# A change to a kernel

A Trainium2 kernel in raw Bass. Each change is traced through the code before it is run; then its result is given, and at the end why.

## The inputs

The reference program's inputs, by name, type and shape:

~~~text
x: float32 [128, 32, 128]
cond_2048: float32 [128, 256]
L0_cond_W_in: float32 [512, 128]
L0_cond_W_conv: float32 [256, 1, 4]
L0_cond_b_conv: float32 [256]
L0_cond_ln_g: float32 [256]
L0_cond_ln_b: float32 [256]
L0_cond_W_xproj: float32 [48, 256]
L0_cond_W_dt: float32 [16, 16]
L0_cond_b_dt: float32 [16]
L0_cond_A_log: float32 [16]
L0_cond_D: float32 [256]
L0_cond_W_out: float32 [128, 256]
L0_ffn_Wqkv: float32 [6, 128, 3072]
L0_ffn_q_scale: float32 [6, 64]
L0_ffn_k_scale: float32 [6, 64]
L0_ffn_Wo: float32 [6, 1024, 128]
L0_ffn_ln_g: float32 [6, 128]
L0_ffn_ln_b: float32 [6, 128]
L0_ffn_W1: float32 [6, 128, 682]
L0_ffn_b1: float32 [6, 682]
L0_ffn_W2: float32 [6, 341, 128]
L0_ffn_b2: float32 [6, 128]
~~~

## The kernel

This version passes the check below. Parts that the changes do not touch are left out, as marked.

~~~python
from contextlib import ExitStack
import numpy as np
import concourse.bass as bass
from concourse import mybir
F32 = mybir.dt.float32
BF16 = mybir.dt.bfloat16
F32R = mybir.dt.float32r
ALU = mybir.AluOpType
ACT = mybir.ActivationFunctionType
AX = mybir.AxisListType
P = 128
B, S, DM = 128, 32, 128
# ... lines 13 to 16 left out
DEPTH, HEADS, DH = 6, 16, 64
INNER = HEADS * DH
HID = 341
QK_SCALE = 8.0
TOKENS = B * S
TILE_B = P // S
GT = 4
GTOK = GT * P
TILES = TOKENS // P
GROUPS = TILES // GT
NG = DEPTH * GROUPS
NT = NG * GT
HP = HEADS // 2
HBLK = [(0, 128), (128, 128), (256, HID - 256)]
LN_EPS = 1e-5
NORM_SHIFT = 20
NEG = -1e30
ROT_OPS = 6
FFN_DMAS = 10
EXP_LN = "natural_log_exp_and_others"
def wait_for(eng, sem, count):
    if isinstance(count, int) and count <= 0:
        return
    eng.wait_ge(sem, count)
def cond_block(nc, d, res):
    with ExitStack() as ctx:
        def sb(name, shape, dt=F32):
            return ctx.enter_context(nc.sbuf_tensor(name, shape, dt))
        def pb(name, shape):
            return ctx.enter_context(nc.psum_tensor(name, shape, F32))
        def sem(name):
            return ctx.enter_context(nc.semaphore(name))
        ident = sb("c_ident", [P, P])
# ... lines 50 to 105 left out
        ln_done = sem("c_ln_done")
# ... lines 107 to 233 left out
                def square(b, k):
                    act.wait_ge(shifted, b + 1)
                    wait_for(act, sums_done, b - 1)
                    act.activation(sqs[:, k, :, :], xn[:, bass.ds(b * NB, NB), :], ACT.Square).then_inc(sq_done, 1)
# ... lines 238 to 317 left out
        scan_phase(nc, ctx, sb, sem, pb, dict(ident=ident, xn=xn, gate=gate, nrm=nrm, neg_a=neg_a, proj_w=proj_w,
                                              woutT=woutT, bdt=bdt, dskip=dskip, ptr=ptr, pproj=pgate, res=res, u=u))
def scan_phase(nc, ctx, sb, sem, pb, a):
    ident, xn, gate, nrm, neg_a = a["ident"], a["xn"], a["gate"], a["nrm"], a["neg_a"]
    proj_w, woutT, bdt, dskip, ptr, pproj, res, u = (a[k] for k in "proj_w woutT bdt dskip ptr pproj res u".split())
# ... lines 323 to 335 left out
    py = [pb(f"s_py{k}", [P, 512]) for k in range(2)]
# ... lines 337 to 345 left out
    zT_done, zT_copied, out_done, res_written, zeroed = (sem(n) for n in (
        "s_zT_done", "s_zT_copied", "s_out_done", "s_res_written", "s_zeroed"))
    at = lambda buf, t: buf[:, bass.ds(t, 1), :].rearrange("p o c -> p (o c)")
    live = lambda t: not isinstance(t, int) or 0 <= t < S
# ... lines 350 to 357 left out
    with nc.Block() as block:
        @block.tensor
        def _(pe):
# ... lines 361 to 366 left out
            def project(t):
                pe.wait_ge(xT_copied, t + 1)
                wait_for(pe, proj_read, 2 * t)
                wait_for(pe, dt_pre, t)
                for f in range(2):
                    last = pe.matmul(pproj[:, 0:NPROJ], xnT[:, f, :], proj_w[:, f, :], start=(f == 0), stop=(f == 1))
                last.then_inc(proj_done, 1)
# ... lines 374 to 387 left out
            def output(t):
                pe.wait_ge(zT_copied, t + 1)
                wait_for(pe, res_written, t)
                for f in range(2):
                    last = pe.matmul(pout[:, 0:P], woutT[:, f, :], zT[:, f, :], start=(f == 0), stop=(f == 1))
# ... lines 393 to 464 left out
        def _(dve):
            def project(t, k):
                dve.wait_ge(proj_done, t + 1)
                wait_for(dve, u_ready, DS * (t - 1))
                dve.tensor_scalar(bd[:, k, :], pproj[:, 0:DS], nrm[:, bass.ds(t, 1)], None, ALU.mult)\
                    .then_inc(proj_read, 1)
                wait_for(dve, cdiag_ready, t - 1)
                dve.tensor_copy(cm[:, k, :], pproj[:, DS:2 * DS]).then_inc(proj_read, 1)
                wait_for(dve, dt_tanh, t)
                dve.tensor_tensor(dtp[:], pproj[:, 2 * DS:NPROJ], bdt[:], ALU.add).then_inc(dt_pre, 1)
# ... lines 475 to 507 left out
            dve.memset(h[:, 1, :, :], 0.0).then_inc(zeroed, 1)
            dve.wait_ge(zeroed, 1)
            turns(dve, turn)
def stack(nc, d, res):
    with ExitStack() as ctx:
        def sb(name, shape, dt=F32):
            return ctx.enter_context(nc.sbuf_tensor(name, shape, dt))
        def pb(name, shape):
            return ctx.enter_context(nc.psum_tensor(name, shape, F32))
        def sem(name):
            return ctx.enter_context(nc.semaphore(name))
        ident = sb("ident_sb", [P, P])
        ident_b = sb("ident_b", [P, P], BF16)
        center = sb("center_sb", [P, P])
        mean = sb("mean_sb", [P, P])
        mask_f = sb("mask_f", [P, HEADS * S])
        mask_b = sb("mask_b", [P, HEADS * S], BF16)
# ... lines 525 to 530 stand in the diff
        wo = sb("wo", [P, HP, DM])
        w1 = sb("w1", [DM, 2 * HID])
        w2 = sb("w2", [P, 3, DM])
        b1 = sb("b1", [P, 2, 3])
# ... lines 535 to 547 stand in the diff
        v = sb("v", [P, GT, INNER])
        top = sb("top", [P, HEADS])
        sm = sb("sm", [P, HEADS * S])
        pr = sb("pr", [P, HEADS * S])
        den = sb("den", [P, HEADS])
        rden = sb("rden", [P, HEADS])
        pT = sb("pT", [P, HEADS, P])
        oT = sb("oT", [P, 2, HP, GT, P])
        fs = sb("fs", [DM, GTOK])
        fc = sb("fc", [DM, GTOK])
        fsq = sb("fsq", [DM, GTOK])
        frs = sb("frs", [DM, GTOK])
        fn = sb("fn", [DM, GTOK])
        gt = sb("gt", [P, 3, GTOK])
        pa = [pb(f"pa{k}", [P, INNER]) for k in range(2)]
        px = pb("px", [P, INNER])
        ps = pb("ps", [P, HEADS * S])
# ... lines 565 to 573 stand in the diff
        heads = lambda ap: ap.rearrange("p (h e) -> p h e", e=DH)
        halves = lambda ap: ap.rearrange("p (h f e) -> p h f e", f=2, e=DH // 2)
        keys = lambda ap: ap.rearrange("p (h j) -> p h j", j=S)
        over = lambda ap, n: ap.unsqueeze(2).to_broadcast([P, ap.shape[1], n])
        per_head = lambda ap: ap.unsqueeze(1).to_broadcast([P, HEADS, ap.shape[1]])
        def late(copy, dst, src):
            dst = dst.rearrange("p (b t) -> p b t", t=S)
            src = src.rearrange("p (b t) -> p b t", t=S)
            return copy(dst[:, :, 1:S], src[:, :, 0:S - 1])
        def group_steps(eng, body, new_layer):
            new_layer(0)
            body(0)
            body(1)
            with eng.Fori(2, GROUPS) as i:
                body(i)
            with eng.Fori(1, DEPTH) as l:
                new_layer(l)
                with eng.Fori(0, GROUPS) as g:
                    body(l * GROUPS + g)
            body(NG)
            body(NG + 1)
        class Live:
            def __init__(self, i, j):
                k = i if isinstance(i, int) else 2
                n = k * GT + j
                last = NG if isinstance(i, int) else NG + 9
                nt = last * GT
                self.qkv = n < nt
                self.score = 1 <= n <= nt
# ... lines 603 to 608 stand in the diff
                for dst, name in ((ident, "ident"), (center, "center"), (mean, "mean"), (mask_f, "mask")):
                    sp.dma_start(dst[:], d[name]).then_inc(s["const_loaded"], 16)
                sp.dma_start(rot_const[:].rearrange("p a e -> p (a e)"), d["rot"]).then_inc(s["const_loaded"], 16)
                def of(name, l):
                    ap = d[name][bass.ds(l, 1)]
                    return ap.rearrange("o a b -> (o a) b") if len(ap.shape) == 3 else ap
                def load_qkv(l):
                    sp.dma_start(w_raw[:], of("Wqkv", l)).then_inc(s["wqkv_loaded"], 16)
                def load_scales(l):
                    for c, name in enumerate(("q_scale", "k_scale")):
                        sp.dma_start(qk_scale[:, c, :], of(name, l).to_broadcast([P, DH]))\
# ... lines 620 to 622 left out
                def load_ffn(l):
                    sp.dma_start(w1[:], of("W1", l)).then_inc(s["ffn_loaded"], 16)
# ... lines 625 to 629 left out
                    for c in range(2):
                        at = c * HID
# ... lines 632 to 635 left out
                    for c, name in enumerate(("ffn_ln_g", "ffn_ln_b", "b2")):
                        sp.dma_start(ln_par[:, c:c + 1], of(name, l).rearrange("o p -> p o"))\
                            .then_inc(s["ffn_loaded"], 16)
# ... lines 639 to 641 left out
                load_ffn(0)
                def next_layer(l):
                    sp.wait_ge(s["wo_done"], l * GROUPS)
                    load_wo(l)
                    sp.wait_ge(s["res_ready"], l * GROUPS + GROUPS)
                    load_ffn(l)
                with sp.Fori(1, DEPTH) as l:
                    sp.wait_ge(s["w_lo_ready"], 3 * l)
                    load_qkv(l)
                    sp.wait_ge(s["rot_ready"], ROT_OPS * l)
                    load_scales(l)
# ... lines 653 to 684 stand in the diff
                            rows = slice(b * S, (b + 1) * S)
                            last = pe.matmul(ps[rows, hp * 2 * S:(hp + 1) * 2 * S], qT[:, hp, rows],
                                             kT[:, hp, b, :, :].rearrange("p h j -> p (h j)"), start=False, stop=True,
                                             skip_group_check=True)
                    last.then_inc(s["scores_done"], 1)
                def weigh_values(n, j, scored):
                    pe.wait_ge(s["pT_done"], TILE_B * (n + 1))
                    pe.wait_ge(s["v_out"], n + 1)
                    if scored:
                        pe.wait_ge(s["tk_out"], 2 * (n + 2))
                    else:
                        pe.wait_ge(s["pv_out"], n)
                    for h in range(HEADS):
                        at = (h % 2) * DH
                        last = pe.matmul(px[at:at + DH, (h // 2) * P:(h // 2 + 1) * P],
                                         v[:, (j - 2) % GT, h * DH:(h + 1) * DH], pT[:, h, :], start=True, stop=True,
                                         skip_group_check=True)
                    last.then_inc(s["pv_done"], 1)
                def project_out(g, lo, hi):
                    if lo == 0:
                        pe.wait_ge(s["pv_out"], GT * (g + 1))
                        pe.wait_ge(s["wo_loaded"], (g // GROUPS + 1) * 16)
                        wait_for(pe, s["res_ready"], g + GROUPS)
                    for hp in range(lo, hi):
                        heads_out = oT[:, bass.ds(g % 2, 1), hp, :, :].rearrange("p o t n -> p (o t n)")
                        last = pe.matmul(pg[:], wo[:, hp, :], heads_out,
                                         start=(hp == 0), stop=(hp == HP - 1))
                    if hi == HP:
                        last.then_inc(s["wo_done"], 1)
                def subtract_mean(g):
                    pe.wait_ge(s["fs_ready"], 2 * (g + 1))
                    pe.wait_ge(s["res_attn"], g + 1)
                    pe.matmul(pg[:], center[:], fs[:], start=True, stop=True).then_inc(s["center_done"], 1)
                def variance(g):
                    pe.wait_ge(s["fsq_ready"], g + 1)
                    pe.matmul(pg[:], mean[:], fsq[:], start=True, stop=True).then_inc(s["var_done"], 1)
                def gate_block(g, k):
                    if k == 0:
                        pe.wait_ge(s["fn_ready"], g + 1)
                        pe.wait_ge(s["ffn_loaded"], (g // GROUPS + 1) * FFN_DMAS * 16)
                    else:
                        pe.wait_ge(s["gate_out"], 3 * g + k)
                    at, m = HBLK[k]
                    pe.matmul(pg[0:m, :], w1[:, HID + at:HID + at + m], fn[:], start=True, stop=True)\
                        .then_inc(s["gate_done"], 1)
                def a_block(g, k):
                    if k == 0:
                        pe.wait_ge(s["gate_out"], 3 * g + 3)
                    else:
                        pe.wait_ge(s["h_ready"], 3 * g + k)
                    at, m = HBLK[k]
                    pe.matmul(pg[0:m, :], w1[:, at:at + m], fn[:], start=True, stop=True).then_inc(s["a_done"], 1)
                def down(g):
                    pe.wait_ge(s["h_ready"], 3 * g + 3)
                    for k, (at, m) in enumerate(HBLK):
                        last = pe.matmul(pg[:], w2[0:m, k, :], gt[0:m, k, :], start=(k == 0), stop=(k == 2))
                    last.then_inc(s["w2_done"], 1)
# ... lines 742 to 816 stand in the diff
                        act.wait_ge(s["v_full"], l * TILES)
                    for c in range(3):
                        at = slice(c * INNER, (c + 1) * INNER)
                        act.copy(w_hi[:, at], w_raw[:, at]).then_inc(s["w_hi_ready"], 1)
                def body(i):
# ... lines 822 to 877 stand in the diff
                            if j == 2 and (not isinstance(g, int) or g >= 2):
# ... lines 879 to 908 stand in the diff
                        dve.wait_ge(s["w_hi_ready"], 3 * l + c + 1)
                        dve.tensor_tensor(w_lo[:, at], w_raw[:, at], w_hi[:, at].bitcast(F32), ALU.subtract)\
                            .then_inc(s["w_lo_ready"], 1)
                def turn_probs(n, lo, hi):
                    dve.wait_ge(s["probs_done"], n + 1)
                    wait_for(dve, s["pv_done"], n)
                    for b in range(lo, hi):
                        rows = slice(b * S, (b + 1) * S)
                        dve.transpose(pT[rows, :, rows], pr[rows, :]).then_inc(s["pT_done"], 1)
                def gated(g, k):
                    m = HBLK[k][1]
                    if k == 0:
                        dve.wait_ge(s["gelu_done"], g + 1)
                    dve.wait_ge(s["a_done"], 3 * g + k + 1)
                    dve.scalar_tensor_tensor(gt[0:m, k, :], pg[0:m, :], b1[0:m, 0, k:k + 1], gt[0:m, k, :],
                                             ALU.add, ALU.mult).then_inc(s["h_ready"], 1)
                def body(i):
# ... lines 926 to 962 stand in the diff
                            dve.wait_ge(s["top_done"], n)
                            wait_for(dve, s["exp_done"], n - 1)
# ... lines 965 to 977 stand in the diff
                            r = res[:, bass.ds((i - 2) % GROUPS * GTOK, GTOK)]
                            dve.scalar_tensor_tensor(r, pg[:], ln_par[:, 2:3], r, ALU.add, ALU.add)\
# ... lines 980 to 985 stand in the diff
                dve.tensor_copy(mask_b[:], mask_f[:]).then_inc(s["mask_ready"], 1)
                dve.memset(top[:], 0.0).then_inc(s["res_ready"], GROUPS)
# ... lines 988 to 1021 stand in the diff
                            .then_inc(s["rot_ready"], 1)
                        for f in range(2):
                            to, frm = slice(f * DH // 2, (f + 1) * DH // 2), slice((1 - f) * DH // 2, (2 - f) * DH // 2)
                            pool.tensor_tensor(rot[:, 2 * c + 1, to], rot_const[:, 2 * c + 1, to], sc[:, frm], ALU.mult)\
                                .then_inc(s["rot_ready"], 1)
                def body(i):
# ... lines 1028 to 1051 stand in the diff
def add_input(nc, d, res):
    with ExitStack() as ctx:
        def sb(name, shape):
            return ctx.enter_context(nc.sbuf_tensor(name, shape, F32))
        def sem(name):
            return ctx.enter_context(nc.semaphore(name))
        ident = sb("o_ident", [P, P])
        x_in = sb("o_x", [P, GROUPS, GT, DM])
        out = sb("o_out", [P, GROUPS, GT, DM])
        pt = [ctx.enter_context(nc.psum_tensor(f"o_pt{k}", [P, GTOK], F32)) for k in range(2)]
        ident_loaded, turned, added, stored = sem("o_loaded"), sem("o_turned"), sem("o_added"), sem("o_stored")
        x_loaded = [sem(f"o_x_loaded{g}") for g in range(GROUPS)]
        view = lambda ap: ap.rearrange("b t m -> (b t) m").rearrange("(g k p) m -> g p k m", k=GT, p=P)
        x_v, out_v = view(d["x"]), view(d["out"])
        with nc.Block() as block:
# ... lines 1067 to 1076 left out
            def _(pe):
                pe.wait_ge(ident_loaded, 16)
                for g in range(GROUPS):
                    wait_for(pe, added, g - 1)
                    for c in range(GT):
                        at = g * GTOK + c * P
                        last = pe.transpose(pt[g % 2][:, c * P:(c + 1) * P], res[:, at:at + P], ident[:])
# ... lines 1084 to 1091 left out
def build(nc, d):
    with ExitStack() as ctx:
        ctx.enter_context(nc.allow_non_contiguous_dma(reason="small parameters laid out as columns"))
        res = ctx.enter_context(nc.sbuf_tensor("res", [DM, TOKENS], F32))
# ... lines 1096 to 1106 left out
def _shape_constants():
# ... lines 1108 to 1112 left out
    half = np.arange(0, DH, 2, dtype=f)
# ... lines 1114 to 1116 left out
    scale = ((half + f(0.4 * DH)) / f(1.4 * DH))[None, :] ** ((t - f(S // 2)) / f(S // 2))[:, None]
    cos, sin = np.cos(freqs), np.sin(freqs)
    row = lambda a, b: np.concatenate([a, b], -1)
    rot = np.concatenate([row(cos * scale, cos * scale), row(-sin * scale, sin * scale),
                          row(cos / scale, cos / scale), row(-sin / scale, sin / scale)], -1)
    rot = np.tile(rot, (P // S, 1))
# ... lines 1123 to 1137 left out
~~~

## The check

Each version is built for the chip and then run in the instruction-level simulator with its race detector on. The run must end, and the outputs must be finite and agree with the reference within bounds. A version can fail by a data race, a semaphore race, a deadlock, NaN or inf, wrong values, a read of memory that it has not written, or a refusal by the build. The simulator fills memory that was never written with NaN and refuses most reads of bytes that still belong to an earlier tile.

## Change 1, to the kernel above

~~~diff
--- before.py
+++ after.py
@@ -525,6 +525,7 @@
         rot_const = sb("rot_const", [P, 4, DH])
         eps_c = sb("eps_c", [P, 1])
         norm_c = sb("norm_c", [P, 1])
+        floor_c = sb("floor_c", [P, 2])
         w_raw = sb("w_raw", [DM, 3 * INNER])
         w_hi = sb("w_hi", [DM, 3 * INNER], F32R)
         w_lo = sb("w_lo", [DM, 3 * INNER], F32R)
@@ -535,13 +536,14 @@
         ln_par = sb("ln_par", [DM, 3])
         qk_scale = sb("qk_scale", [P, 2, DH])
         rot = sb("rot", [P, 4, DH])
-        xs_hi = sb("xs_hi", [DM, 2, P], F32R)
-        xs_lo = sb("xs_lo", [DM, 2, P], F32R)
+        xs_hi = sb("xs_hi", [DM, GTOK], F32R)
+        xs_lo = sb("xs_lo", [DM, GTOK], F32R)
         sq = sb("sq", [P, INNER])
         ss = sb("ss", [P, 2, HEADS])
+        over_floor = sb("over_floor", [P, 2, HEADS])
         ln_ss = sb("ln_ss", [P, 2, HEADS])
-        qk_n = sb("qk_n", [P, 2, INNER])
-        qk_r = sb("qk_r", [P, 2, INNER])
+        inv = sb("inv", [P, 2, 2, HEADS])
+        qk_r = sb("qk_r", [P, 2, 2, INNER])
         qk_t = sb("qk_t", [P, 2, INNER])
         qT = sb("qT", [P, HP, P])
         kT = sb("kT", [P, HP, TILE_B, 2, S])
@@ -565,9 +567,9 @@
         pg = pb("pg", [P, GTOK])
         names = """const_loaded mask_ready zeroed wqkv_loaded wo_loaded ffn_loaded
             qk_scale_loaded rot_ready w_hi_ready w_lo_ready xs_hi_ready xs_ready q_full k_full v_full
-            sq_q sq_k sum_q sum_k clamp_q clamp_k ln_q ln_k inv_q inv_k
-            norm_q norm_k cos_q cos_k sin_q sin_k rot_q rot_k tq_done tq_out tk_done tk_out v_out
-            scores_done top_done sub_done exp_done den_done rden_done probs_done pT_done pv_done pv_out
+            sq_q sq_k sum_q sum_k floored ln_done inv_ready
+            cos_q cos_k sin_q sin_k rot_q rot_k norm_k tq_done tq_out tk_done tk_out v_out
+            scores_done top_done sub_done scaled exp_done den_done rden_done probs_done pT_done pv_done pv_out
             wo_done res_attn fs_ready center_done fc_ready fsq_ready var_done fln_done frs_ready fn_mul fn_ready
             gate_done gate_out gelu_done a_done h_ready w2_done res_ready""".split()
         s = {n: sem(n) for n in names}
@@ -603,6 +605,8 @@
                 self.pv = 2 <= n <= nt + 1
                 self.prev = 1 <= k <= last
                 self.prev2 = 2 <= k <= last + 1
+                self.next = k + 1 < last
+        HALF_TOK = 2 * P
         with nc.Block() as block:
             @block.sync
             def _(sp):
@@ -653,32 +657,25 @@
                     next_layer(l)
             @block.tensor
             def _(pe):
-                def qkv(i, j):
-                    n = i * GT + j
+                def project(i, j, c, full):
                     l, u = i // GROUPS, 3 * j
-                    pe.wait_ge(s["xs_ready"], 2 * (n + 1))
-                    for c, full, free in ((0, "q_full", ("norm_k", n)), (1, "k_full", ("v_out", n)),
-                                          (2, "v_full", ("norm_q", n + 1))):
-                        wait_for(pe, s[free[0]], free[1])
-                        if j == 0:
-                            pe.wait_ge(s["w_lo_ready"], 3 * l + c + 1)
-                        for half in range(2):
-                            at = slice(c * INNER + half * 512, c * INNER + half * 512 + 512)
-                            for k, (x, w) in enumerate(((xs_hi, w_hi), (xs_hi, w_lo), (xs_lo, w_hi))):
-                                last = pe.matmul(pa[(u + c) % 2][:, half * 512:half * 512 + 512], x[:, j % 2, :],
-                                                 w[:, at], start=(k == 0), stop=(k == 2))
-                        last.then_inc(s[full], 1)
-                        yield
-                def transposes(n, c, ready, free, done):
-                    pe.wait_ge(s[ready], n + 1)
-                    wait_for(pe, s[free[0]], free[1])
+                    if j == 0:
+                        pe.wait_ge(s["w_lo_ready"], 3 * l + c + 1)
+                    x_at = slice(j * P, (j + 1) * P)
+                    for half in range(2):
+                        at = slice(c * INNER + half * 512, c * INNER + half * 512 + 512)
+                        for k, (x, w) in enumerate(((xs_hi, w_hi), (xs_hi, w_lo), (xs_lo, w_hi))):
+                            last = pe.matmul(pa[(u + c) % 2][:, half * 512:half * 512 + 512], x[:, x_at],
+                                             w[:, at], start=(k == 0), stop=(k == 2))
+                    last.then_inc(s[full], 1)
+                def transposes(k, c, done):
                     for hp in range(HP):
-                        last = pe.transpose(px[:, hp * P:(hp + 1) * P], qk_r[:, c, hp * P:(hp + 1) * P], ident[:])
+                        last = pe.transpose(px[:, hp * P:(hp + 1) * P], qk_r[:, k, c, hp * P:(hp + 1) * P], ident[:])
                     last.then_inc(s[done], 1)
                 def scores(n):
-                    pe.wait_ge(s["tq_out"], n + 1)
                     wait_for(pe, s["sub_done"], n)
                     pe.matmul(ps[:], ident_b[:], mask_b[:], start=True, stop=False, skip_group_check=True)
+                    pe.wait_ge(s["tq_out"], n + 1)
                     pe.wait_ge(s["tk_out"], 2 * (n + 1))
                     for hp in range(HP):
                         for b in range(TILE_B):
@@ -742,75 +739,70 @@
                 def body(i):
                     for j in range(GT):
                         n, live = i * GT + j, Live(i, j)
-                        part = qkv(i, j) if live.qkv else iter(())
-                        new, old = live.prev, live.prev2
-                        extra = {
-                            0: [old and (lambda: subtract_mean(i - 2)),
-                                old and (lambda: variance(i - 2)),
-                                old and (lambda: gate_block(i - 2, 0)),
-                                None,
-                                None],
-                            1: [old and (lambda: gate_block(i - 2, 1)),
-                                old and (lambda: gate_block(i - 2, 2)),
-                                None,
-                                old and (lambda: a_block(i - 2, 0)),
-                                None],
-                            2: [None,
-                                old and (lambda: a_block(i - 2, 1)),
-                                old and (lambda: a_block(i - 2, 2)),
-                                None,
-                                old and (lambda: down(i - 2))],
-                            3: [None,
-                                new and (lambda: project_out(i - 1, 0, HP // 2)),
-                                new and (lambda: project_out(i - 1, HP // 2, HP)),
-                                None,
-                                None],
-                        }[j]
-                        slot = lambda k: extra[k]() if extra[k] else None
-                        next(part, None)
-                        slot(0)
+                        if live.qkv:
+                            if j % 2 == 0:
+                                pe.wait_ge(s["xs_ready"], 4 * i + j + 2)
+                            wait_for(pe, s["cos_k"], n)
+                            project(i, j, 0, "q_full")
+                        if live.prev2 and j == 2:
+                            a_block(i - 2, 1)
+                        if live.prev2 and j == 1:
+                            gate_block(i - 2, 1)
+                        if live.prev2 and j == 0:
+                            subtract_mean(i - 2)
+                        if live.prev2 and j == 3:
+                            down(i - 2)
                         if live.score:
-                            transposes(n - 1, 0, "rot_q", ("pv_out", n - 2), "tq_done")
-                        slot(1)
-                        next(part, None)
+                            pe.wait_ge(s["rot_q"], n)
+                            wait_for(pe, s["pv_out"], n - 2)
+                            transposes((j - 1) % 2, 0, "tq_done")
+                        if live.qkv:
+                            wait_for(pe, s["v_out"], n)
+                            project(i, j, 1, "k_full")
+                        if live.prev and j == 3:
+                            project_out(i - 1, 0, HP // 2)
+                        if live.prev2 and j == 2:
+                            a_block(i - 2, 2)
+                        if live.prev2 and j == 1:
+                            gate_block(i - 2, 2)
+                        if live.prev2 and j == 0:
+                            variance(i - 2)
                         if live.score:
-                            transposes(n - 1, 1, "rot_k", ("tq_out", n), "tk_done")
-                        slot(2)
-                        next(part, None)
+                            pe.wait_ge(s["norm_k"], n)
+                            pe.wait_ge(s["tq_out"], n)
+                            transposes((j - 1) % 2, 1, "tk_done")
+                        if live.prev and j == 3:
+                            project_out(i - 1, HP // 2, HP)
+                        if live.qkv:
+                            pe.wait_ge(s["cos_q"], n + 1)
+                            pe.wait_ge(s["sin_q"], n + 1)
+                            project(i, j, 2, "v_full")
                         if live.score:
                             scores(n - 1)
-                        slot(3)
+                        if live.prev2 and j == 0:
+                            gate_block(i - 2, 0)
+                        if live.prev2 and j == 1:
+                            a_block(i - 2, 0)
                         if live.pv:
                             weigh_values(n - 2, j, live.score)
-                        slot(4)
                 pe.wait_ge(s["const_loaded"], 5 * 16)
                 pe.wait_ge(s["mask_ready"], 2)
-                pe.wait_ge(s["zeroed"], 8)
+                pe.wait_ge(s["zeroed"], 10)
                 group_steps(pe, body, lambda l: None)
             @block.scalar
             def _(act):
-                def square(c, k, full, n, sq_sem, sum_sem):
-                    act.wait_ge(s[full], n + 1)
-                    wait_for(act, s[sum_sem[0]], n + sum_sem[1])
-                    act.activation(sq[:], pa[k][:], ACT.Square).then_inc(s[sq_sem], 1)
-                def inverse_norm(c, n, clamp, ln, inv):
-                    act.wait_ge(s[clamp], n + 1)
-                    act.activation(ln_ss[:, c, :], ss[:, c, :], ACT.Ln).then_inc(s[ln], 1)
-                    act.wait_ge(s[ln], n + 1)
-                    act.activation(ss[:, c, :], ln_ss[:, c, :], ACT.Exp, scale=-0.5, bias=norm_c[:])\
-                        .then_inc(s[inv], 1)
                 def gate_bias(g, k):
                     m = HBLK[k][1]
                     act.wait_ge(s["gate_done"], 3 * g + k + 1)
                     act.activation(gt[0:m, k, :], pg[0:m, :], ACT.Identity, bias=b1[0:m, 1, k:k + 1])\
                         .then_inc(s["gate_out"], 1)
-                def shift_hi(n, k):
-                    at = bass.ds((n % TILES) * P, P)
-                    act.wait_ge(s["res_ready"], n // GT + 1)
-                    if not isinstance(n, int) or n >= 2:
-                        act.wait_ge(s["v_full"], n - 1)
-                    act.copy(xs_hi[0:64, k, :], res[0:64, at]).then_inc(s["xs_hi_ready"], 1)
-                    late(act.copy, xs_hi[64:P, k, :], res[64:P, at]).then_inc(s["xs_hi_ready"], 1)
+                def shift_hi(g, half):
+                    at = bass.ds((g % GROUPS) * GTOK + half * HALF_TOK, HALF_TOK)
+                    to = slice(half * HALF_TOK, (half + 1) * HALF_TOK)
+                    act.wait_ge(s["res_ready"], g + 1)
+                    wait_for(act, s["v_full"], g * GT - 2 * (1 - half))
+                    act.copy(xs_hi[0:64, to], res[0:64, at]).then_inc(s["xs_hi_ready"], 1)
+                    late(act.copy, xs_hi[64:P, to], res[64:P, at]).then_inc(s["xs_hi_ready"], 1)
                 def new_layer(l):
                     act.wait_ge(s["wqkv_loaded"], 16 * (l + 1))
                     if not isinstance(l, int):
@@ -822,56 +814,77 @@
                     for j in range(GT):
                         n, live = i * GT + j, Live(i, j)
                         u = 3 * j
+                        if live.pv:
+                            act.wait_ge(s["scaled"], n - 1)
+                            wait_for(act, s["pT_done"], TILE_B * (n - 2))
+                            act.activation(pr[:], sm[:], ACT.Exp, scale=QK_SCALE).then_inc(s["exp_done"], 1)
                         if live.qkv:
-                            square(0, u % 2, "q_full", n, "sq_q", ("sum_k", 0))
-                        if live.prev2 and j == 1:
-                            gate_bias(i - 2, 1)
+                            act.wait_ge(s["q_full"], n + 1)
+                            wait_for(act, s["sum_k"], n)
+                            act.activation(sq[:], pa[u % 2][:], ACT.Square).then_inc(s["sq_q"], 1)
+                        if live.score:
+                            act.wait_ge(s["ln_done"], n)
+                            wait_for(act, s["scaled"], n - 2)
+                            wait_for(act, s["norm_k"], n - 2)
+                            act.activation(inv[:, (j - 1) % 2, :, :], ln_ss[:], ACT.Exp, scale=-0.5, bias=norm_c[:])\
+                                .then_inc(s["inv_ready"], 1)
                         if live.prev2 and j == 0:
                             act.wait_ge(s["center_done"], i - 1)
                             act.copy(fc[:], pg[:]).then_inc(s["fc_ready"], 1)
-                            act.wait_ge(s["fc_ready"], i - 1)
-                            act.activation(fsq[:], fc[:], ACT.Square).then_inc(s["fsq_ready"], 1)
+                        if live.qkv and live.next and j == 2:
+                            shift_hi(i + 1, 0)
+                        if live.qkv and j == 0:
+                            shift_hi(i, 1)
                         if live.score:
                             act.wait_ge(s["tq_done"], n)
                             act.copy(qT[:].rearrange("p h n -> p (h n)"), px[:]).then_inc(s["tq_out"], 1)
+                        if live.prev2 and j == 0:
+                            act.wait_ge(s["fc_ready"], i - 1)
+                            act.activation(fsq[:], fc[:], ACT.Square).then_inc(s["fsq_ready"], 1)
+                        if live.prev2 and j == 1:
+                            gate_bias(i - 2, 1)
                         if live.qkv:
-                            inverse_norm(0, n, "clamp_q", "ln_q", "inv_q")
+                            act.wait_ge(s["k_full"], n + 1)
+                            act.wait_ge(s["sum_q"], n + 1)
+                            act.activation(sq[:], pa[(u + 1) % 2][:], ACT.Square).then_inc(s["sq_k"], 1)
                         if live.prev2 and j == 0:
                             act.wait_ge(s["var_done"], i - 1)
                             act.activation(frs[:], pg[:], ACT.Ln, bias=eps_c[:]).then_inc(s["fln_done"], 1)
-                            act.wait_ge(s["fln_done"], i - 1)
-                            act.activation(frs[:], frs[:], ACT.Exp, scale=-0.5).then_inc(s["frs_ready"], 1)
                         if live.prev2 and j == 1:
                             gate_bias(i - 2, 2)
-                        if live.qkv:
-                            square(1, (u + 1) % 2, "k_full", n, "sq_k", ("sum_q", 1))
+                        if live.prev2 and j == 0:
+                            act.wait_ge(s["fln_done"], i - 1)
+                            act.activation(pg[:], frs[:], ACT.Exp, scale=-0.5).then_inc(s["frs_ready"], 1)
                         if live.score:
                             act.wait_ge(s["tk_done"], n)
                             for half in range(2):
                                 rows = slice(half * DH, (half + 1) * DH)
                                 act.copy(kT[rows, :, :, half, :].rearrange("p h b j -> p (h b) j"),
                                          px[rows, :].rearrange("p (h j) -> p h j", j=S)).then_inc(s["tk_out"], 1)
-                        if live.qkv:
-                            inverse_norm(1, n, "clamp_k", "ln_k", "inv_k")
-                            if not isinstance(n, int) or n + 1 < NT:
-                                shift_hi(n + 1, (j + 1) % 2)
-                        if live.prev2 and j == 0:
-                            gate_bias(i - 2, 0)
                         if live.prev2 and j == 1:
                             act.wait_ge(s["gate_out"], 3 * (i - 1))
                             act.activation(gt[:], gt[:], ACT.Gelu).then_inc(s["gelu_done"], 1)
                             act.preload_act_table_set(EXP_LN)
-                        if live.qkv:
-                            act.wait_ge(s["v_full"], n + 1)
-                            act.copy(v[:, j, :], pa[(u + 2) % 2][:]).then_inc(s["v_out"], 1)
                         if live.prev and j == 3:
                             at = (i - 1) % GROUPS * GTOK
                             act.wait_ge(s["res_attn"], i)
                             act.copy(fs[0:64, :], res[0:64, bass.ds(at, GTOK)]).then_inc(s["fs_ready"], 1)
                             late(act.copy, fs[64:P, :], res[64:P, bass.ds(at, GTOK)]).then_inc(s["fs_ready"], 1)
-                        if live.score:
-                            act.wait_ge(s["sub_done"], n)
-                            act.activation(pr[:], sm[:], ACT.Exp, scale=QK_SCALE).then_inc(s["exp_done"], 1)
+                        if live.prev2 and j == 0:
+                            act.wait_ge(s["ffn_loaded"], ((i - 2) // GROUPS + 1) * FFN_DMAS * 16)
+                            act.wait_ge(s["fn_mul"], i - 1)
+                            act.activation(fn[:], fn[:], ACT.Identity, scale=ln_par[:, 0:1], bias=ln_par[:, 1:2])\
+                                .then_inc(s["fn_ready"], 1)
+                        if live.qkv:
+                            act.wait_ge(s["v_full"], n + 1)
+                            act.copy(v[:, j, :], pa[(u + 2) % 2][:]).then_inc(s["v_out"], 1)
+                            act.wait_ge(s["sum_q"], n + 1)
+                            act.wait_ge(s["sum_k"], n + 1)
+                            act.activation(over_floor[:], ss[:], ACT.Relu, scale=2.0 ** NORM_SHIFT,
+                                           bias=floor_c[:, 0:1]).then_inc(s["floored"], 1)
+                            act.wait_ge(s["floored"], n + 1)
+                            act.activation(ln_ss[:], over_floor[:], ACT.Ln, bias=floor_c[:, 1:2])\
+                                .then_inc(s["ln_done"], 1)
                         if live.pv:
                             g = i if j >= 2 else i - 1
                             act.wait_ge(s["pv_done"], n - 1)
@@ -879,30 +892,30 @@
                                 act.wait_ge(s["wo_done"], g - 1)
                             act.copy(oT[:, bass.ds(g % 2, 1), :, (j - 2) % GT, :].rearrange("p o h n -> p (o h) n"),
                                      px[:].rearrange("p (h n) -> p h n", n=P)).then_inc(s["pv_out"], 1)
+                        if live.prev2 and j == 0:
+                            gate_bias(i - 2, 0)
                 act.preload_act_table_set(EXP_LN)
-                act.wait_ge(s["zeroed"], 8)
+                act.wait_ge(s["zeroed"], 10)
                 shift_hi(0, 0)
                 group_steps(act, body, new_layer)
             @block.vector
             def _(dve):
-                def sum_squares(c, n, sq_sem, sum_sem, clamp, inv):
+                def sum_squares(c, n, sq_sem, sum_sem):
                     dve.wait_ge(s[sq_sem], n + 1)
-                    wait_for(dve, s[inv], n)
+                    wait_for(dve, s["floored"], n)
                     dve.reduce_sum(ss[:, c, :], heads(sq[:]), AX.X).then_inc(s[sum_sem], 1)
-                    dve.wait_ge(s[sum_sem], n + 1)
-                    dve.tensor_scalar(ss[:, c, :], ss[:, c, :], 2.0 ** NORM_SHIFT, 1e-24 * 2.0 ** NORM_SHIFT,
-                                      ALU.mult, ALU.max).then_inc(s[clamp], 1)
-                def normalise(c, k, n, inv, sin, norm):
-                    dve.wait_ge(s[inv], n + 1)
-                    wait_for(dve, s[sin], 2 * n)
-                    dve.tensor_tensor(heads(qk_n[:, c, :]), heads(pa[k][:]), over(ss[:, c, :], DH), ALU.mult)\
-                        .then_inc(s[norm], 1)
-                def times_cos(c, i, n, norm, done, cos):
-                    dve.wait_ge(s[norm], n + 1)
-                    dve.wait_ge(s["rot_ready"], ROT_OPS * (i // GROUPS + 1))
-                    wait_for(dve, s[done], n)
-                    dve.tensor_tensor(heads(qk_r[:, c, :]), heads(qk_n[:, c, :]), per_head(rot[:, 2 * c, :]), ALU.mult)\
-                        .then_inc(s[cos], 1)
+                def times_cos(c, n, j, k, sq_sem, turned, cos):
+                    dve.wait_ge(s[sq_sem], n + 1)
+                    wait_for(dve, s[turned], n - 1)
+                    dve.tensor_tensor(heads(qk_r[:, j % 2, c, :]), heads(pa[k][:]), per_head(rot[:, 2 * c, :]),
+                                      ALU.mult).then_inc(s[cos], 1)
+                def times_sin(c, n, k, sq_sem, rotated, sin):
+                    dve.wait_ge(s[sq_sem], n + 1)
+                    wait_for(dve, s[rotated], n)
+                    table = rot[:, 2 * c + 1, :].rearrange("p (f e) -> p f e", f=2)
+                    dve.tensor_tensor(halves(qk_t[:, c, :]), halves(pa[k][:])[:, :, ::-1, :],
+                                      table.unsqueeze(1).to_broadcast([P, HEADS, 2, DH // 2]), ALU.mult)\
+                        .then_inc(s[sin], 1)
                 def new_layer(l):
                     for c in range(3):
                         at = slice(c * INNER, (c + 1) * INNER)
@@ -926,37 +939,32 @@
                     for j in range(GT):
                         n, live = i * GT + j, Live(i, j)
                         u = 3 * j
-                        if live.qkv:
-                            sum_squares(0, n, "sq_q", "sum_q", "clamp_q", "inv_q")
                         if live.prev2 and j == 2:
                             gated(i - 2, 1)
                         if live.qkv:
-                            normalise(0, u % 2, n, "inv_q", "sin_q", "norm_q")
+                            if j == 0:
+                                dve.wait_ge(s["rot_ready"], ROT_OPS * (i // GROUPS + 1))
+                            sum_squares(0, n, "sq_q", "sum_q")
+                            times_cos(0, n, j, u % 2, "sq_q", "tq_done", "cos_q")
+                            times_sin(0, n, u % 2, "sq_q", "rot_q", "sin_q")
                         if live.pv:
-                            turn_probs(n - 2, 0, 1)
+                            turn_probs(n - 2, 0, 2)
                         if live.prev2 and j == 0:
+                            dve.wait_ge(s["fc_ready"], i - 1)
                             dve.wait_ge(s["frs_ready"], i - 1)
-                            dve.wait_ge(s["ffn_loaded"], ((i - 2) // GROUPS + 1) * FFN_DMAS * 16)
-                            dve.tensor_tensor(fn[:], fc[:], frs[:], ALU.mult).then_inc(s["fn_mul"], 1)
-                            dve.wait_ge(s["fn_mul"], i - 1)
-                            dve.tensor_scalar(fn[:], fn[:], ln_par[:, 0:1], ln_par[:, 1:2], ALU.mult, ALU.add)\
-                                .then_inc(s["fn_ready"], 1)
-                        if live.qkv:
-                            sum_squares(1, n, "sq_k", "sum_k", "clamp_k", "inv_k")
-                        if live.pv:
-                            turn_probs(n - 2, 1, 2)
-                        if live.qkv:
-                            normalise(1, (u + 1) % 2, n, "inv_k", "sin_k", "norm_k")
+                            dve.tensor_tensor(fn[:], fc[:], pg[:], ALU.mult).then_inc(s["fn_mul"], 1)
                         if live.pv:
                             turn_probs(n - 2, 2, TILE_B)
                         if live.prev2 and j == 2:
                             gated(i - 2, 2)
+                        if live.qkv:
+                            times_sin(1, n, (u + 1) % 2, "sq_k", "rot_k", "sin_k")
                         if live.prev and j == 3:
                             dve.wait_ge(s["wo_done"], i)
                             r = res[:, bass.ds((i - 1) % GROUPS * GTOK, GTOK)]
                             dve.tensor_tensor(r, pg[:], r, ALU.add).then_inc(s["res_attn"], 1)
                         if live.qkv:
-                            times_cos(0, i, n, "norm_q", "tq_done", "cos_q")
+                            sum_squares(1, n, "sq_k", "sum_k")
                         if live.score:
                             dve.wait_ge(s["scores_done"], n)
                             dve.tensor_reduce(top[:], keys(ps[:]), AX.X, ALU.max).then_inc(s["top_done"], 1)
@@ -965,13 +973,14 @@
                             dve.tensor_tensor(keys(sm[:]), keys(ps[:]), over(top[:], S), ALU.subtract)\
                                 .then_inc(s["sub_done"], 1)
                         if live.qkv:
-                            times_cos(1, i, n, "norm_k", "tk_done", "cos_k")
+                            times_cos(1, n, j, (u + 1) % 2, "sq_k", "tk_done", "cos_k")
                         if live.prev2 and j == 1:
                             gated(i - 2, 0)
                         if live.score:
                             dve.wait_ge(s["exp_done"], n)
                             dve.reduce_sum(den[:], keys(pr[:]), AX.X).then_inc(s["den_done"], 1)
                             dve.wait_ge(s["den_done"], n)
+                            wait_for(dve, s["probs_done"], n - 1)
                             dve.reciprocal(rden[:], den[:]).then_inc(s["rden_done"], 1)
                         if live.prev2 and j == 2:
                             dve.wait_ge(s["w2_done"], i - 1)
@@ -980,6 +989,8 @@
                                 .then_inc(s["res_ready"], 1)
                 dve.memset(eps_c[:], LN_EPS).then_inc(s["zeroed"], 1)
                 dve.memset(norm_c[:], 0.5 * NORM_SHIFT * float(np.log(2.0))).then_inc(s["zeroed"], 1)
+                dve.memset(floor_c[:, 0:1], -1e-24 * 2.0 ** NORM_SHIFT).then_inc(s["zeroed"], 1)
+                dve.memset(floor_c[:, 1:2], 1e-24 * 2.0 ** NORM_SHIFT).then_inc(s["zeroed"], 1)
                 dve.memset(gt[:], 0.0).then_inc(s["zeroed"], 1)
                 dve.wait_ge(s["const_loaded"], 5 * 16)
                 dve.tensor_copy(ident_b[:], ident[:]).then_inc(s["mask_ready"], 1)
@@ -988,34 +999,28 @@
                 group_steps(dve, body, new_layer)
             @block.gpsimd
             def _(pool):
-                def shift_lo(n, k):
-                    at = bass.ds((n % TILES) * P, P)
+                def shift_lo(g, half):
+                    at = bass.ds((g % GROUPS) * GTOK + half * HALF_TOK, HALF_TOK)
+                    to = slice(half * HALF_TOK, (half + 1) * HALF_TOK)
+                    chunk = 2 * g + half
                     rest = lambda dst, src: pool.tensor_tensor(dst, src, hi, ALU.subtract)
-                    pool.wait_ge(s["xs_hi_ready"], 2 * n + 2)
-                    hi = xs_hi[0:64, k, :].bitcast(F32)
-                    rest(xs_lo[0:64, k, :], res[0:64, at]).then_inc(s["xs_ready"], 1)
-                    pool.wait_ge(s["xs_ready"], 2 * n + 1)
-                    hi = xs_hi[64:P, k, :].bitcast(F32).rearrange("p (b t) -> p b t", t=S)[:, :, 1:S]
-                    late(rest, xs_lo[64:P, k, :], res[64:P, at]).then_inc(s["xs_ready"], 1)
-                    pool.wait_ge(s["xs_ready"], 2 * n + 2)
-                def times_sin(c, n, norm, sin, rot_done):
-                    pool.wait_ge(s[norm], n + 1)
-                    wait_for(pool, s[rot_done], n)
-                    src, dst = halves(qk_n[:, c, :]), halves(qk_t[:, c, :])
-                    table = rot[:, 2 * c + 1, :].rearrange("p (f e) -> p f e", f=2)
-                    for f in range(2):
-                        pool.tensor_tensor(dst[:, :, f, :], src[:, :, 1 - f, :],
-                                           table[:, f, :].unsqueeze(1).to_broadcast([P, HEADS, DH // 2]), ALU.mult)\
-                            .then_inc(s[sin], 1)
-                def rotate(c, n, cos, sin, rot_done):
-                    pool.wait_ge(s[sin], 2 * n + 2)
+                    pool.wait_ge(s["xs_hi_ready"], 2 * chunk + 2)
+                    hi = xs_hi[0:64, to].bitcast(F32)
+                    rest(xs_lo[0:64, to], res[0:64, at]).then_inc(s["xs_ready"], 1)
+                    pool.wait_ge(s["xs_ready"], 2 * chunk + 1)
+                    hi = xs_hi[64:P, to].bitcast(F32).rearrange("p (b t) -> p b t", t=S)[:, :, 1:S]
+                    late(rest, xs_lo[64:P, to], res[64:P, at]).then_inc(s["xs_ready"], 1)
+                    pool.wait_ge(s["xs_ready"], 2 * chunk + 2)
+                def rotate(c, n, k, cos, sin, rotated):
+                    pool.wait_ge(s[sin], n + 1)
                     pool.wait_ge(s[cos], n + 1)
-                    pool.tensor_tensor(qk_r[:, c, :], qk_r[:, c, :], qk_t[:, c, :], ALU.add).then_inc(s[rot_done], 1)
+                    pool.tensor_tensor(qk_r[:, k, c, :], qk_r[:, k, c, :], qk_t[:, c, :], ALU.add)\
+                        .then_inc(s[rotated], 1)
                 def new_layer(l):
                     pool.wait_ge(s["qk_scale_loaded"], 32 * (l + 1))
                     if not isinstance(l, int):
                         pool.wait_ge(s["cos_k"], l * TILES)
-                        pool.wait_ge(s["sin_k"], 2 * l * TILES)
+                        pool.wait_ge(s["sin_k"], l * TILES)
                     for c in range(2):
                         sc = qk_scale[:, c, :]
                         pool.tensor_tensor(rot[:, 2 * c, :], rot_const[:, 2 * c, :], sc, ALU.mult)\
@@ -1028,24 +1033,33 @@
                     for j in range(GT):
                         n, live = i * GT + j, Live(i, j)
                         if live.qkv and j == 0:
-                            pool.wait_ge(s["rot_ready"], ROT_OPS * (i // GROUPS + 1))
+                            shift_lo(i, 1)
                         if live.qkv:
-                            times_sin(0, n, "norm_q", "sin_q", "rot_q")
-                            times_sin(1, n, "norm_k", "sin_k", "rot_k")
-                            if not isinstance(n, int) or n + 1 < NT:
-                                shift_lo(n + 1, (j + 1) % 2)
-                            rotate(0, n, "cos_q", "sin_q", "rot_q")
-                            rotate(1, n, "cos_k", "sin_k", "rot_k")
+                            rotate(0, n, j % 2, "cos_q", "sin_q", "rot_q")
+                        if live.score:
+                            pool.wait_ge(s["sub_done"], n)
+                            pool.wait_ge(s["inv_ready"], n)
+                            pool.tensor_tensor(keys(sm[:]), keys(sm[:]), over(inv[:, (j - 1) % 2, 0, :], S), ALU.mult)\
+                                .then_inc(s["scaled"], 1)
+                        if live.qkv:
+                            rotate(1, n, j % 2, "cos_k", "sin_k", "rot_k")
+                            pool.wait_ge(s["rot_k"], n + 1)
+                            pool.wait_ge(s["inv_ready"], n + 1)
+                            k_r = heads(qk_r[:, j % 2, 1, :])
+                            pool.tensor_tensor(k_r, k_r, over(inv[:, j % 2, 1, :], DH), ALU.mult)\
+                                .then_inc(s["norm_k"], 1)
                         if live.score:
                             pool.wait_ge(s["rden_done"], n)
                             pool.tensor_tensor(keys(pr[:]), keys(pr[:]), over(rden[:], S), ALU.mult)\
                                 .then_inc(s["probs_done"], 1)
+                        if live.qkv and live.next and j == 2:
+                            shift_lo(i + 1, 0)
                 pool.memset(kT[:], 0.0).then_inc(s["zeroed"], 1)
                 pool.memset(pT[:], 0.0).then_inc(s["zeroed"], 1)
                 pool.memset(xs_hi[:].bitcast(F32), 0.0).then_inc(s["zeroed"], 1)
                 pool.memset(xs_lo[:].bitcast(F32), 0.0).then_inc(s["zeroed"], 1)
                 pool.memset(fs[:], 0.0).then_inc(s["zeroed"], 1)
-                pool.wait_ge(s["zeroed"], 8)
+                pool.wait_ge(s["zeroed"], 10)
                 pool.wait_ge(s["const_loaded"], 5 * 16)
                 shift_lo(0, 0)
                 group_steps(pool, body, new_layer)
~~~

### Trace

**Step 1. The diff in order.**
- Buffers: `floor_c`, `over_floor` and `inv` are new. `xs_hi`/`xs_lo` become `[DM, GTOK]`, `qk_n` goes, and `qk_r` gets two slots.
- Semaphores: the clamp, ln, inv and `norm_q` names go. `floored`, `ln_done`, `inv_ready` and `scaled` arrive, and `norm_k` changes its producer. `Live.next` is new.
- PE: the generator becomes inline calls with new waits. The mask matmul moves ahead of the `tq_out` wait.
- ACT: half-group shifts, Exp moved to the next trip, Relu floor, `inv`, frs written into `pg`, and the fn affine.
- DVE: cos and sin read `pa` directly, and fn reads `pg`.
- Pool: `sm` scaling, the k norm, and half-group `shift_lo`. `zeroed` waits become 10.

**Step 2. Setup.** DVE increments `zeroed` for eps_c, norm_c, two floor_c columns and gt, which is 5. Pool adds kT, pT, xs_hi, xs_lo and fs, which is 5. The total is 10, as all three waits say. Growth is about 2.4 KiB per partition, since `qk_n` pays for the second `qk_r` slot. The large buffers shown add to about 190 KiB, under roughly 208.

**Step 3. The xs chunks.** Chunk c = 2g+half. ACT issues chunk 0 before the loop, chunk 1 at i=0 j=0, chunk 2 at i=0 j=2, and chunk 3 at i=1 j=0. Pool follows the same order. PE waits 4i+2 at j=0 and 4i+4 at j=2, which are exactly chunks 2i and 2i+1. Does an overwrite meet a reader? `v_full` must reach 4g-2 for half 0 (tiles 0 and 1 of the previous group) and 4g for half 1. Those tiles needed `xs_ready`, so Pool's read of the old `xs_hi` is covered too. At register i = NG-1, `live.next` is still true, so chunk 2·NG is copied. Its `res_ready` need is NG+1 = 49 of a final 56, met early, and it reads group 0 of `res`, already final. It is surplus but harmless.

**Step 4. The `pa` buffers.** Tile j uses `pa[u%2]` for q and v and the other for k; the next tile's q takes the k buffer. Readers of k are Square, `times_sin` and `times_cos`. PE's q waits `cos_k` ≥ n. `times_cos` waited `sq_k`, and sin was issued earlier on DVE. Is sin's read surely finished? The Trainium skill's PSUM page calls VectorE's queue strict FIFO, and its Vector engine page says the next op ordinarily starts only after the pipe drains, except where an instruction is not held. `sum_squares(1)` also stands between sin and cos, so sin's read precedes the completion of cos by two instructions. The v projection waits both `cos_q` and `sin_q`; k waits `v_out`. ACT and DVE never share a bank here, since cos and sin wait for the Square.

**Step 5. Operands.** cos and sin each take one PSUM input and one SBUF table. `fn = fc * pg` also has one. ACT writes `pg` as fp32, legal. Pool touches only sm, inv, qk_r, pr and xs. The reversed slice `halves(pa)[:, :, ::-1, :]` gives destination half f the source half 1-f, matching the old loop. It has three free dims with a negative middle step. The builder's handling of `::-1` is not visible, which leaves a small doubt.

**Step 6. Norm values.** relu(ss·2^20 - f) + f equals max(ss·2^20, f), as before. The bias restores the shift. k is scaled after rotation, which is linear; q's factor is applied per query row in `sm` after the maximum is subtracted, and it is positive. Masked entries, about -1e30, stay finite unless q's norm is nearly zero.

**Step 7. Slots.** `qk_r[j%2]` at n waits `tq_done`/`tk_done` n-1, the transpose of tile n-2. `(j-1)%2` at j=0 is 1, the slot of the previous j=3. `inv` at n waits `scaled` and `norm_k` n-2, the last users of its slot. `qk_t` waits `rot` n. `ss` waits `floored` n; `sq` alternates on sum_q and sum_k. `pr` waits `pT_done` 4(n-2), the transposes of the preceding tile. `rden` waits `probs_done` n-1. `sm` waits `exp_done` n-1.

**Step 8. Can the k norm deadlock?** Pool at tile n waits `inv_ready` n+1, made by ACT at tile n+1. ACT first needs `scaled` n, which Pool makes before that wait, then `q_full` n+2. That needs `cos_k` n+1, which DVE issues before its `exp_done` wait. DVE's `exp_done` n comes from ACT's first act of tile n+1. The cycle is open. At n=0, `inv_ready` 1 comes at ACT tile 1; for tile NT-1, from body(NG) j=0, where `live.score` holds; the last Exp is at NT+1, where `live.pv` holds.

**Step 9. Layer edge.** DVE ends tile 32l-1 waiting `exp_done`. ACT reaches that Exp after `new_layer(l)`, whose visible needs are the weight DMA and `v_full` 32l, neither needing DVE's next layer. DVE then makes w_lo, PE projects q, ACT makes `inv`, Pool finishes norm_k and rebuilds `rot`. DVE's `rot_ready` wait comes after w_lo, so that closes. Pool had waited every cos and sin before rewriting `rot`.

**Step 10. The `pg` chain.** subtract_mean → fc copy → fsq → variance → Ln → Exp into `pg` (after `fln_done`) → `fn_mul` → fn affine → `fn_ready` → gate_block 0. DVE waits both `fc_ready` and `frs_ready`. DVE's lost `ffn_loaded` wait is inherited through `gelu_done`, behind ACT's own wait, before b1 or b2 is read. gate 1, gate 2 and a 0 at j=1 and a 1, a 2 at j=2 match ACT's and DVE's order. `down` at j=3 follows a q projection needing `cos_k`, issued before DVE's `w2_done` wait. project_out waits `res_ready` g+8, so `pg` is free.

**Step 11. `px` and `ps`.** The q transpose waits `pv_out` n-2, the k transpose `tq_out`, and weigh_values `tk_out` 2n. The early mask matmul still waits `sub_done`, so DVE has finished with `ps`.

**Step 12. Weighing.** No fault was found. The riskiest new access is DVE's repeated direct read of `pa` while PE reuses it; `wait_for(pe, s["cos_k"], n)` closes it, together with the `cos_q`/`sin_q` waits. Remaining doubt lies in the reversed slice and the race detector's view of in-order DVE reads. A pass is forecast.

Verdict before the run: it passes the check (chance of passing: 80 in 100).

### Result

The version passed the check. It also gave the right result on a Trainium2 chip.

## Why change 1 passed

A near version failed with a data race:

~~~text
RaceCondition: Serialization hazard (Pool instruction with Q7 core 0 reading SBUF partitions 64-79 then Pool instruction with Q7 core 4 reading SBUF partitions 64-79): the earlier instruction is Pool instruction #197 and engine Pool is only synchronized with Pool instructions through #195 when the current instruction issues; two Q7 cores both reading, or both writing, the same 16 SBUF partitions at the same time can corrupt data and hang the Pool engine (seen on trn2 hardware). Make the Pool engine wait for the earlier instruction's completion before it issues the current one.
Earlier instruction:
[cut]
~~~

From that version to this one:

~~~diff
--- before.py
+++ after.py
@@ -1008,6 +1008,8 @@
                     hi = xs_hi[0:64, to].bitcast(F32)
                     rest(xs_lo[0:64, to], res[0:64, at]).then_inc(s["xs_ready"], 1)
+                    pool.wait_ge(s["xs_ready"], 2 * chunk + 1)
                     hi = xs_hi[64:P, to].bitcast(F32).rearrange("p (b t) -> p b t", t=S)[:, :, 1:S]
                     late(rest, xs_lo[64:P, to], res[64:P, at]).then_inc(s["xs_ready"], 1)
+                    pool.wait_ge(s["xs_ready"], 2 * chunk + 2)
                 def rotate(c, n, k, cos, sin, rotated):
                     pool.wait_ge(s[sin], n + 1)
~~~

The easiest place to break is `shift_lo`, rewritten here for half groups. Its second subtraction works on `xs_lo[64:P, to]`, so its operands start at partition 64. Since Q7 cores are counted from the operand's start partition, core 0 serves 64-79 there. In Pool instructions starting at partition 0 over all 128, such as `rotate` or the table products of `new_layer`, core 4 serves 64-79.

The near version lacks both waits. Its message gives core 0 and then core 4 reading 64-79, with Pool synchronised only through #195 while the earlier instruction is #197. That instruction is likely the `late(rest, ...)` half, followed by a full-height instruction. The message does not name the buffers.

`pool.wait_ge(s["xs_ready"], 2 * chunk + 2)` closes this order. `pool.wait_ge(s["xs_ready"], 2 * chunk + 1)` guards the opposite order: a full-height instruction, the low half, then the high half. The first half's completion needs all eight cores, as the Trainium skill's GPSIMD page says, so earlier work is done as well.

The deciding rule, two cores both reading the same 16 partitions, comes from the message. That page only warns of stale reads between cores and the missing barrier. The kernel before the change had both waits too.

The trace in hindsight. The forecast was right, but no step tested Pool's cores against each other. Step 3 traced the chunks through `xs_ready` and passed over the waits inside `shift_lo`; step 12 named the reads of `pa` as the riskiest access.

Step 5 is false in "Pool touches only sm, inv, qk_r, pr and xs": Pool also uses `qk_t`, `qk_scale`, `rden`, `res` and the `rot` tables, and clears `kT`, `pT` and `fs`. All are SBUF, so its conclusion stands.

Step 4's "by two instructions" fits only n=0; from n=1 `times_cos` is at least the fourth instruction after `times_sin`, behind two reductions and a subtraction, and at j=3 from group 1 on the residual addition stands between them too.

The counts of steps 3, 8 and 11 recount correctly. The pass settles the doubt about `::-1` and, for the checker, the in-order reads of `pa`.

To carry over. When a change rewrites Pool instructions whose operands start at partition 64 beside ones that start at 0, map core to partitions from each start and find the completion wait that separates each pair, even when both only read.
